# A change to a kernel

A Trainium2 kernel in raw Bass. Each change is traced through the code before it is run; then its result is given, and at the end why.

## The inputs

The reference program's inputs, by name, type and shape:

~~~text
x: float32 [4, 512, 512]
ctx_2048: float32 [4, 64, 512]
mask_BxS2_ik0: int32 [4, 64]
g_xattn: float32 [1]
g_ffn: float32 [1]
L0_xattn_Wq: float32 [512, 512]
L0_xattn_bq: float32 [512]
L0_xattn_Wk: float32 [512, 512]
L0_xattn_bk: float32 [512]
L0_xattn_Wv: float32 [512, 512]
L0_xattn_bv: float32 [512]
L0_xattn_Wo: float32 [512, 512]
L0_xattn_bo: float32 [512]
L0_xattn_ln_gamma: float32 [512]
L0_xattn_ln_beta: float32 [512]
L0_xattn_residual_scale: float32 []
L0_ffn_gate_weight: float32 [8, 512]
L0_ffn_gate_up_proj: float32 [8, 2048, 512]
L0_ffn_down_proj: float32 [8, 512, 1024]
~~~

## The kernel

This version passes the check below. Parts that the changes do not touch are left out, as marked.

~~~python
import concourse.bass as bass
from concourse import mybir
from contextlib import ExitStack
ALU = mybir.AluOpType
ACT = mybir.ActivationFunctionType
AX = mybir.AxisListType
F32 = mybir.dt.float32
F32R = mybir.dt.float32r
I32 = mybir.dt.int32
F16 = mybir.dt.float16
P = 128
H = 512
KC = H // P
NB = 4
S = 512
TT = S // P
NT = NB * TT
TOK = NB * S
T = 64
CT = (NB + 1) * T
NH, HD = 16, 32
PAIRS = NH // 2
E = 8
I = 1024
TOPK = 2
GU = 4
DH = 2
# ... lines 28 to 31 left out
SLOTT = MAXT + 3
EPS = 1e-5
INV_SCALE = float(HD) ** -0.5
CLIP = 50.0 / INV_SCALE
NEG_BIG = -3.0e38
# ... lines 37 to 42 stand in the diff
        def sb(name, shape, dt=F32, scope=st):
            return scope.enter_context(nc.sbuf_tensor(name, shape, dt))
        def sem(name):
            return st.enter_context(nc.semaphore(name))
        bank = [st.enter_context(nc.psum_tensor(f"bank{i}", [P, 512], F32)) for i in range(8)]
# ... lines 48 to 73 left out
        pa = ExitStack()
        o_un = sb("o_un", [P, KC, S], F32, pa)
        sc = sb("sc", [P, 2, S], F32, pa)
        ex = sb("ex", [P, 2, S], F32, pa)
        o_hi = sb("o_hi", [P, KC, S], F32R, pa)
        o_lo = sb("o_lo", [P, KC, S], F32R, pa)
# ... lines 80 to 86 left out
        xt_hi = sb("xt_hi", [P, KC, S], F32R, pa)
        xt_lo = sb("xt_lo", [P, KC, S], F32R, pa)
        q_hi = sb("q_hi", [P, KC, S], F32R, pa)
        q_lo = sb("q_lo", [P, KC, S], F32R, pa)
# ... lines 91 to 94 left out
        ex_hi = sb("ex_hi", [P, RING, S], F32R, pa)
        ex_lo = sb("ex_lo", [P, RING, S], F32R, pa)
        ht = sb("ht", [P, 2, KC, P], F32, pa)
        k_all = sb("k_all", [P, KC, NB * T], F32, pa)
        crs = ExitStack()
        c_raw = sb("c_raw", [P, KC, CT], F32, crs)
        crs.close()
        v_all = sb("v_all", [P, NB + 1, H], F32, pa)
        kbd_hi = sb("kbd_hi", [P, KC, P], F32R, pa)
# ... lines 104 to 117 stand in the diff
        bcol = sb("bcol", [P, 2, KC], F32, pa)
        lim = sb("lim", [P, NB], F32, pa)
        mask_sb = sb("mask_sb", [P, NB], I32, pa)
        st_a = sb("st_a", [P, TT, 6], F32, pa)
# ... lines 122 to 179 left out
        base = sb("base", [P, E], F32, pr)
# ... lines 181 to 187 left out
        def f32(ap):
            return ap.bitcast(F32)
        wload = [sem(f"attn_weights{w}_loaded") for w in range(4)]
        cload, xload, rload, crload, setup = (sem(n) for n in
            ("constants_loaded", "x_loaded", "residual_loaded", "context_loaded", "pool_setup"))
        gates_ready, w_hi_done, w_lo_done = sem("gates_ready"), sem("attn_w_hi"), sem("attn_w_lo")
        dset, row_load = sem("vector_setup"), sem("bias_rows_loaded")
        wk_load = [sem(f"key_weight_chunk{k}_loaded") for k in range(1, KC)]
        wk_h, wk_l = sem("key_weight_hi"), sem("key_weight_lo")
        ln_bias, ln_stats, ln_mean, ln_var, ln_rstd, hs_done = (sem(n) for n in
            ("ln_bias", "ln_stats", "ln_mean", "ln_var", "ln_rstd", "hs_done"))
        xt_tr, xt_h, xt_l = sem("xt_transposed"), sem("xt_hi_done"), sem("xt_lo_done")
        c_h, c_l, kv_mm, kv_sb, k_h, k_l, v_h, v_l = (sem(n) for n in
            ("context_hi", "context_lo", "kv_product", "kv_biased", "k_hi_placed", "k_lo_placed",
             "v_hi_placed", "v_lo_placed"))
        q_mm, q_h, q_l = sem("q_product"), sem("q_hi_done"), sem("q_lo_done")
        s_mm, s_clip, s_exp, e_h, e_l = (sem(n) for n in
            ("scores_product", "scores_clipped", "exp_done", "exp_hi_done", "exp_lo_done"))
        pair_mm, o_ev, den_c, den_r, r_h, r_l, r_mm, o_nd, o_h, o_l = (sem(n) for n in
# ... lines 207 to 212 stand in the diff
        hstats, hmean, hvar, hrstd, hbias, h_done = (sem(n) for n in
            ("h_stats", "h_mean", "h_var", "h_rstd", "h_bias", "h_done"))
        bo_done = sem("delta_bias_split")
        h_tr, h_ev, lg_mm, lg_done = (sem(n) for n in ("h_transposed", "h_evacuated", "logits_product", "logits_done"))
        x1_store = [sem(f"x1_tile{t}_stored") for t in range(TT)]
        h_store = [sem(f"h_tile{t}_stored") for t in range(TT)]
        pad_store = sem("pad_rows_stored")
        entry, entry_tok = sem("slot_entries_placed"), sem("slot_entries_token")
        rt, rt_pool, rt_act, rt_pe = (sem(n) for n in ("routing_vector", "routing_pool", "routing_act", "routing_product"))
        slots, cw_ready, cw_store = sem("slots_ready"), sem("combine_weights_ready"), sem("combine_weights_stored")
        w_next, w_moved = sem("slot_weights_taken"), sem("slot_weights_moved")
        tables = sem("tables_ready")
        raw_in = [sem(f"raw_piece{p}_loaded") for p in range(GU + DH)]
        gu_hi, gu_split, dn_h, dn_split = (sem(n) for n in ("gu_hi_done", "gu_split_done", "down_hi_done", "down_split_done"))
        idx_g, idx_s, gath, scat = (sem(n) for n in ("gather_index", "scatter_index", "rows_gathered", "rows_scattered"))
        gt_tr, gt_h, gt_l = sem("slot_rows_transposed"), sem("slot_rows_hi"), sem("slot_rows_lo")
        gu_mm, silu_done, hid_done, hd_tr, hd_h, hd_l = (sem(n) for n in
            ("gate_up_product", "silu_done", "hidden_done", "hidden_transposed", "hidden_hi", "hidden_lo"))
        y_mm, y_ready, y_free = sem("down_product"), sem("y_ready"), sem("y_added")
        block = st.enter_context(nc.Block())
        def product3(eng, psum, a_hi, a_lo, b_hi, b_lo, n=KC, first=True, last=True):
            for k in range(n):
                for j, (a, b) in enumerate(((a_hi, b_hi), (a_hi, b_lo), (a_lo, b_hi))):
                    mm = eng.matmul(psum, a(k), b(k), start=(first and k == 0 and j == 0),
                                    stop=(last and k == n - 1 and j == 2))
            return mm
        k_bank = (bank[0], bank[1], bank[6], bank[7])
        LAST = NB - 1
        tail_bank = (bank[4], bank[5], bank[6], bank[7])
# ... lines 242 to 251 left out
        def _(sp):
# ... lines 253 to 291 left out
            for t in range(TT):
                sp.wait_ge(x1_store[t], 16 * (NB + 1))
                sp.wait_ge(h_store[t], 16 * (NB + 1))
# ... lines 295 to 308 left out
        def _(dve):
# ... lines 310 to 313 left out
            dve.tensor_tensor(c_lo[:, :, :], c_raw[:, :, :], f32(c_hi[:, :, :]), ALU.subtract).then_inc(c_l, 1)
            def split_weight(w):
                hi, lo = (a.rearrange("p k n -> p (k n)") for a in weight_halves[w])
                dve.wait_ge(w_hi_done, w)
                if w == 3:
                    dve.scalar_tensor_tensor(out=lo, in0=raw[:, w, :], scalar=tg[:, 2:3], in1=f32(hi),
                                             op0=ALU.mult, op1=ALU.subtract).then_inc(w_lo_done, 1)
                else:
                    dve.tensor_tensor(lo, raw[:, w, :], f32(hi), ALU.subtract).then_inc(w_lo_done, 1)
            def ln_statistics(n, tiles=range(TT)):
# ... lines 324 to 336 left out
                dve.tensor_scalar(mn_a[:, :], mv_a[:, :, 0], -1.0, None, ALU.mult)
                dve.tensor_scalar(ve_a[:, :], mv_a[:, :, 1], EPS, None, ALU.add).then_inc(ln_var, 1)
            def x_low(n, k):
                dve.wait_ge(xt_h, n * KC + k + 1)
                dve.tensor_tensor(xt_lo[:, k, :], bank[k % 2][:, :], f32(xt_hi[:, k, :]),
                                  ALU.subtract).then_inc(xt_l, 1)
            def q_low(n, m):
                dve.wait_ge(q_h, n * KC + m + 1)
                dve.scalar_tensor_tensor(out=q_lo[:, m, :], in0=bank[2 + m % 2][:, :], scalar=bcol[:, 0, m:m + 1],
                                         in1=f32(q_hi[:, m, :]), op0=ALU.add, op1=ALU.subtract).then_inc(q_l, 1)
            def k_low(n):
                for g in range(4):
                    r = slice(g * HD, g * HD + HD)
                    c = slice((g % 2) * T, (g % 2) * T + T)
                    dve.wait_ge(k_h, n * 4 + g + 1)
                    dve.tensor_tensor(kbd_lo[r, :, c], k_all[r, :, bass.ds(n * T, T)], f32(kbd_hi[r, :, c]),
                                      ALU.subtract).then_inc(k_l, 1)
            def v_low(n):
                for i in range(4):
                    q, g = i // 2, i % 2
                    r = slice(g * T, g * T + T)
# ... lines 358 to 371 stand in the diff
                dve.tensor_tensor(o_un[:, m, :], bank[m % 2][:, :], o_un[:, m, :], ALU.mult).then_inc(o_nd, 1)
            def update_and_residual(n, u, r, last=False):
                delta = None if u is None else tail_bank[u] if last else bank[2 + u % 2]
                if r is not None:
                    dve.wait_ge(dgam, n * TT + r + 1)
                    dve.wait_ge(drstd, n * TT + r + 1)
                    if last:
                        dve.wait_ge(last_xb, r + 1)
                        dve.wait_ge(x1_store[r], 16 * NB)
                    else:
                        dve.wait_ge(xb_done, n * TT + r + 1)
                    dve.scalar_tensor_tensor(out=xr[:, r, :], in0=dh[:, r, :], scalar=rs[:, r:r + 1],
                                             in1=(xs if last else xr)[:, r, :],
                                             op0=ALU.mult, op1=ALU.add).then_inc(x1_done, 1)
                    dve.wait_ge(x1_done, n * TT + r + 1)
                    dve.bn_stats(st6h[:, r, :], xr[:, r, :]).then_inc(hstats, 1)
                if u is not None:
                    dve.wait_ge(d_mm, n * TT + u + 1)
                    dve.bn_stats(st6[:, u, :], delta[:, :]).then_inc(dstats, 1)
                if r is not None:
# ... lines 392 to 394 left out
                if r is not None:
                    dve.wait_ge(hmean, n * TT + r + 1)
                    dve.tensor_scalar(veh[:, r:r + 1], mvh[:, r, 1:2], EPS, None, ALU.add).then_inc(hvar, 1)
                if u is not None:
# ... lines 399 to 404 left out
                    dve.scalar_tensor_tensor(out=dh[:, u, :], in0=delta[:, :], scalar=mv[:, u, 0:1],
                                             in1=rows[:, 2, :], op0=ALU.subtract, op1=ALU.mult).then_inc(dgam, 1)
# ... lines 407 to 410 left out
            def clip(b, s, first=False):
                dve.wait_ge(s_mm, b * PAIRS + s + 1)
                if not first:
                    dve.wait_ge(s_exp, b * PAIRS + s - 1)
# ... lines 415 to 459 left out
            for k in range(KC):
                dve.wait_ge(wk_h, k + 1)
                dve.tensor_tensor(wk_lo[:, k, :], raw[:, 0, k * H:(k + 1) * H], f32(wk_hi[:, k, :]),
                                  ALU.subtract).then_inc(wk_l, 1)
# ... lines 464 to 467 left out
            dve.tensor_scalar(lim[:, :], mask_sb[:, :], 0.5, 2.0 * CLIP, ALU.is_gt, ALU.mult).then_inc(dset, 1)
            dve.wait_ge(kv_mm, 1)
            for m in range(KC):
                kb = dve.tensor_scalar(k_all[:, m, :], k_bank[m][:, 0:NB * T], bcol[:, 1, m:m + 1], None, ALU.add)
# ... lines 472 to 474 left out
            def v_bias(i, places):
                dve.wait_ge(kv_mm, i + 2)
                for place in places:
                    dve.tensor_tensor(v_all[:, place, :], bank[2 + (place - 1) % NB][:, :], rows[:, 0, :],
                                      ALU.add).then_inc(kv_sb, 1)
            dve.wait_ge(row_load, 16)
            v_bias(0, (NB, 0))
# ... lines 482 to 497 left out
            dve.wait_ge(gates_ready, 1)
            dve.tensor_scalar(rows[:, 1, :], rows[:, 1, :], tg[:, 2:3], None, ALU.mult).then_inc(dset, 1)
            dve.tensor_scalar(rows[:, 2:4, :], rows[:, 2:4, :], tg[:, 0:1], None, ALU.mult).then_inc(dset, 1)
# ... lines 501 to 507 stand in the diff
            dve.wait_ge(bo_done, 2)
            dve.tensor_tensor(bo_two[LO_ROW:LO_ROW + 1, :], rows[LO_ROW:LO_ROW + 1, 1, :],
# ... lines 510 to 517 stand in the diff
                dve.wait_ge(o_h, LAST * KC + m + 1)
                dve.tensor_tensor(o_lo[:, m, 0:S // 2], o_un[:, m, 0:S // 2], f32(o_hi[:, m, 0:S // 2]),
                                  ALU.subtract).then_inc(o_l, 1)
            batch(0, False, True)
# ... lines 522 to 524 left out
                normalise(LAST - 1, m)
            clip(LAST, 2)
            clip(LAST, 3)
            update_and_residual(LAST - 1, 0, None)
# ... lines 529 to 535 stand in the diff
                first_half_low(m - 1)
            first_half_low(KC - 1)
            for m in range(KC):
                normalise_half(1, m)
# ... lines 540 to 542 left out
            for t in range(TT + 1):
                update_and_residual(LAST, t if t < TT else None, t - 1 if t > 0 else None, last=True)
            for t in range(TT):
                keep_logits(NB - 1, t)
            def split_lo(dst, hi, p, done):
                dve.tensor_tensor(dst.rearrange("p k n -> p (k n)"), raw[:, p, :],
                                  f32(hi.rearrange("p k n -> p (k n)")), ALU.subtract).then_inc(done, 1)
# ... lines 550 to 563 left out
            def choose(c, lg, m):
                link(dve.tensor_reduce(m[:, :, 0], lg, AX.X, ALU.max))
                link(dve.tensor_tensor(eq[:, :, :], lg, bc(m[:, :, :]), ALU.is_equal))
                link(dve.scalar_tensor_tensor(out=tmp3[:, :, :], in0=eq[:, :, :], scalar=-float(E),
                                              in1=iota_e[:, :, :], op0=ALU.mult, op1=ALU.add))
# ... lines 569 to 630 left out
            dve.tensor_tensor(gt_lo[:, :, :].rearrange("p k n -> p (k n)"), bank[6][:, :],
                              f32(gt_hi[:, :, :].rearrange("p k n -> p (k n)")), ALU.subtract).then_inc(gt_l, 1)
# ... lines 633 to 636 left out
            with dve.Fori(0, used) as g:
                expert = dve.value_load(tile_tab[0:1, bass.ds(g, 1), 0:1].rearrange("p a b -> p (a b)"), min_val=0, max_val=E - 1)
                last = dve.value_load(tile_tab[0:1, bass.ds(g, 1), 1:2].rearrange("p a b -> p (a b)"), min_val=0, max_val=1)
                first = dve.value_load(tile_tab[0:1, bass.ds(g, 1), 2:3].rearrange("p a b -> p (a b)"), min_val=0, max_val=1)
                def hidden_lo(p):
                    dve.wait_ge(hd_h, g * GU + p + 1)
                    dve.tensor_tensor(hd_lo[:, 2 * p:2 * p + 2, :].rearrange("p k n -> p (k n)"),
                                      bank[4 + p % 2][:, 0:256],
                                      f32(hd_hi[:, 2 * p:2 * p + 2, :].rearrange("p k n -> p (k n)")),
                                      ALU.subtract).then_inc(hd_l, 1)
# ... lines 647 to 652 left out
                with dve.If(first):
                    down_lo(0)
                for p in range(GU):
                    dve.wait_ge(silu_done, g * GU + p + 1)
                    dve.tensor_tensor(hid[:, p, :], silu[:, p, :], bank[p][:, 256:512], ALU.mult).then_inc(hid_done, 1)
                    if p >= 2:
                        hidden_lo(p - 2)
                    if p < 2:
                        with dve.If(last):
                            next_lo(p)
                    if p == 1:
                        with dve.If(first):
# ... lines 665 to 668 left out
                dve.tensor_tensor(gt_lo[:, :, :].rearrange("p k n -> p (k n)"), bank[6][:, :],
                                  f32(gt_hi[:, :, :].rearrange("p k n -> p (k n)")), ALU.subtract).then_inc(gt_l, 1)
                with dve.If(last):
                    next_lo(2)
                    next_lo(3)
        @block.gpsimd
        def _(pool):
            pool.memset(ident[:, :], 0.0).then_inc(setup, 1)
            pool.wait_ge(setup, 1)
# ... lines 678 to 698 stand in the diff
            pool.dma_start(pad_cw, f32(kbd_hi[:, 0, 0:E])).then_inc(pad_store, 16)
            def ln_inverse(n):
                pool.wait_ge(ln_var, n + 1)
                pool.tensor_tensor(rs_a[:, :], ve_a[:, :], mhalf[:, :], ALU.pow).then_inc(ln_rstd, 1)
                pool.wait_ge(ln_rstd, n + 1)
                pool.tensor_tensor(nm_a[:, :], mn_a[:, :], rs_a[:, :], ALU.mult).then_inc(ln_bias, 1)
            def o_low(n, m):
                pool.wait_ge(o_h, n * KC + m + 1)
                pool.tensor_tensor(o_lo[:, m, :], o_un[:, m, :], f32(o_hi[:, m, :]), ALU.subtract).then_inc(o_l, 1)
# ... lines 708 to 713 left out
            def inverse_h(n, t):
# ... lines 715 to 718 left out
                pool.tensor_scalar(nmh[:, t:t + 1], mvh[:, t, 0:1], rsh[:, t:t + 1], -1.0,
                                   ALU.mult, ALU.mult).then_inc(hbias, 1)
            def ex_low(b, s):
                pool.wait_ge(e_h, b * PAIRS + s + 1)
                pool.tensor_tensor(ex_lo[:, s % RING, :], ex[:, s % 2, :], f32(ex_hi[:, s % RING, :]),
                                   ALU.subtract).then_inc(e_l, 1)
            def batch(b, back, front):
# ... lines 726 to 733 left out
                if front:
# ... lines 735 to 748 left out
                if back:
                    inverse_delta(b - 1, 3)
                    inverse_h(b - 1, 2)
                    inverse_h(b - 1, 3)
# ... lines 753 to 759 stand in the diff
                          allow_small_or_imprecise_dtypes=True).then_inc(rt_pool, 1)
            pattern(iota_e[:, :, :], [[0, NT], [1, E]], -E, 0)
            pattern(iota_e2[:, :, :], [[0, NT], [1, E]], -2 * E, 0)
            pattern(iota_n[:, :, :], [[0, E], [P, 16]], 0, 0)
            pattern(iota_tile[:, :], [[1, SLOTT]], 0, 0)
            pattern(iota_p[:, :], [[1, P]], 0, 0)
            pattern(tok1[:, :], [[P, NT]], 1, 1)
            pattern(pidx[:, :], [[0, 1]], TOK + 1, 1)
# ... lines 768 to 771 left out
            pool.affine_select(out=upper[:, :], in_=upper[:, :], compare_op=ALU.is_gt, fill=0.0,
                               base=0, pattern=[[1, P]], channel_multiplier=-1).then_inc(rt_pool, 1)
            pool.affine_select(out=tri[:, :, :], in_=tri[:, :, :], compare_op=ALU.is_ge, fill=0.0,
                               base=0, pattern=[[1, E], [-1, E]], channel_multiplier=0).then_inc(rt_pool, 1)
# ... lines 776 to 798 left out
            for m in range(KC):
                pool.wait_ge(o_h, NT + m + 1)
                pool.tensor_tensor(o_lo[:, m, S // 2:S], o_un[:, m, S // 2:S], f32(o_hi[:, m, S // 2:S]),
                                   ALU.subtract).then_inc(o_l2, 1)
# ... lines 803 to 817 left out
            pool.tensor_tensor(w_oh[:, :, :, :], oh[:, :, :, :], wk[:, :, :].unsqueeze(3).to_broadcast(NE4),
                               ALU.mult).then_inc(rt_pool, 1)
# ... lines 820 to 822 left out
            for t in range(NT):
                pool.tensor_scalar(tok_tile[:, 1, t, :], iota_tile[:, :], tile_f[:, 1, t:t + 1], tok1[:, t:t + 1],
                                   ALU.is_equal, ALU.mult).then_inc(entry_tok, 1)
# ... lines 826 to 865 left out
            for t in range(TT):
                pool.wait_ge(x1_store[t], 16 * (NB + 1))
        @block.scalar
        def _(act):
# ... lines 870 to 875 left out
            act.activation(c_hi[:, :, :], c_raw[:, :, :], ACT.Copy).then_inc(c_h, 1)
            def split_weight(w):
                act.wait_ge(wload[w], 16)
                hi = weight_halves[w][0].rearrange("p k n -> p (k n)")
                if w == 3:
                    act.wait_ge(dset, 1)
                    act.activation(hi, raw[:, w, :], ACT.Copy, scale=tg[:, 2:3]).then_inc(w_hi_done, 1)
                else:
                    act.activation(hi, raw[:, w, :], ACT.Copy).then_inc(w_hi_done, 1)
            def normalise_x(n, tiles=range(TT)):
                act.wait_ge(ln_bias, n + 1)
                for t in tiles:
                    act.activation(hs[:, t, :], xs[:, t, :], ACT.Identity, scale=rs_a[:, t:t + 1],
                                   bias=nm_a[:, t:t + 1]).then_inc(hs_done, 1)
            def x_high(n, chunks=range(KC)):
                for k in chunks:
                    act.wait_ge(xt_tr, n * KC + k + 1)
                    act.activation(xt_hi[:, k, :], bank[k % 2][:, :], ACT.Copy).then_inc(xt_h, 1)
# ... lines 894 to 897 left out
            def k_high(n):
                for g in range(4):
                    r = slice(g * HD, g * HD + HD)
                    act.activation(kbd_hi[r, :, (g % 2) * T:(g % 2) * T + T], k_all[r, :, bass.ds(n * T, T)],
                                   ACT.Copy).then_inc(k_h, 1)
            def v_high(n):
                for i in range(4):
                    q, g = i // 2, i % 2
                    act.activation(vbd_hi[g * T:g * T + T, :, q, 2 * q + g, :], v_heads(n, q, g),
                                   ACT.Copy).then_inc(v_h, 1)
            def o_high(n, m):
                act.wait_ge(o_nd, n * KC + m + 1)
                act.activation(o_hi[:, m, :], o_un[:, m, :], ACT.Copy).then_inc(o_h, 1)
            def normalise_h(n, t):
                act.wait_ge(x1_done, n * TT + t + 1)
                act.wait_ge(hbias, n * TT + t + 1)
                act.activation(dh[:, t, :], xr[:, t, :], ACT.Identity, scale=rsh[:, t:t + 1],
                               bias=nmh[:, t:t + 1]).then_inc(h_done, 1)
            def h_copy(n, t, tail=False):
# ... lines 917 to 919 left out
                act.activation(ht[:, t % 2, :, :].rearrange("p k n -> p (k n)"), h_bank(t, tail)[:, :],
                               ACT.Copy).then_inc(h_ev, 1)
            def keep_logits(n, t):
                act.wait_ge(lg_mm, n * TT + t + 1)
                act.activation(logits[:, bass.ds(n * TT + t, 1), :].rearrange("p a e -> p (a e)"),
                               h_bank(t, False)[:, 0:E], ACT.Copy).then_inc(lg_done, 1)
            def exp_and_high(b, s, first=False):
                act.wait_ge(s_clip, b * PAIRS + s + 1)
                if not first:
                    act.wait_ge(e_l, b * PAIRS + s - 1)
                act.activation(ex[:, s % 2, :], sc[:, s % 2, :], ACT.Exp, scale=INV_SCALE).then_inc(s_exp, 1)
                act.wait_ge(s_exp, b * PAIRS + s + 1)
# ... lines 932 to 948 stand in the diff
                    act.wait_ge(e_l, b * PAIRS + s - 1)
                    act.activation(ex[:, s % 2, :], sc[:, s % 2, :], ACT.Exp, scale=INV_SCALE).then_inc(s_exp, 1)
                    act.wait_ge(s_exp, b * PAIRS + s + 1)
                    if s >= RING or back:
                        act.wait_ge(pair_mm, b * PAIRS + s - RING + 1)
                    act.activation(ex_hi[:, s % RING, :], ex[:, s % 2, :], ACT.Copy).then_inc(e_h, 1)
# ... lines 955 to 988 stand in the diff
                if not back:
# ... lines 990 to 1003 stand in the diff
                    q_high(b + 1, 1)
                    v_high(b + 1)
                    exp_and_high(b + 1, 0)
                    exp_and_high(b + 1, 1)
# ... lines 1008 to 1010 left out
                if front:
# ... lines 1012 to 1015 left out
                if front:
# ... lines 1017 to 1019 left out
            for k in range(KC):
                act.wait_ge(wk_load[k - 1] if k else wload[0], 16)
                act.activation(wk_hi[:, k, :], raw[:, 0, k * H:(k + 1) * H], ACT.Copy).then_inc(wk_h, 1)
            split_weight(1)
            split_weight(2)
            act.wait_ge(cload, 64)
# ... lines 1026 to 1032 stand in the diff
            v_high(0)
            q_high(0, 0)
            q_high(0, 1)
            exp_and_high(0, 0, True)
# ... lines 1037 to 1042 left out
            def o_high_half(half):
                cols = slice(half * (S // 2), (half + 1) * (S // 2))
                act.wait_ge(d_mm, (LAST - 1 + half) * TT + 2 * (1 - half))
                for m in range(KC):
                    act.wait_ge(o_nd, (LAST + half) * KC + m + 1)
# ... lines 1048 to 1064 stand in the diff
            o_high_half(1)
            keep_logits(LAST - 1, 0)
            for t in range(1, TT):
                normalise_h(LAST - 1, t)
                h_copy(LAST - 1, t)
                keep_logits(LAST - 1, t)
            def split_hi(dst, p, done):
                act.activation(dst.rearrange("p k n -> p (k n)"), raw[:, p, :], ACT.Copy).then_inc(done, 1)
# ... lines 1073 to 1076 left out
            normalise_h(NB - 1, 0)
            first_gu(0)
            normalise_h(NB - 1, 1)
            h_copy(NB - 1, 0, tail=True)
            normalise_h(NB - 1, 2)
            h_copy(NB - 1, 1, tail=True)
            normalise_h(NB - 1, 3)
            h_copy(NB - 1, 2, tail=True)
            h_copy(NB - 1, 3, tail=True)
# ... lines 1086 to 1092 left out
            act.activation(gt_hi[:, :, :].rearrange("p k n -> p (k n)"), bank[6][:, :], ACT.Copy).then_inc(gt_h, 1)
            act.activation(w_nxt[:, :], xg[:, H:H + 1], ACT.Copy).then_inc(w_next, 1)
            act.wait_ge(w_next, 1)
            act.activation(w_cur[:, :], w_nxt[:, :], ACT.Copy).then_inc(w_moved, 1)
            used = act.value_load(n_tiles[0:1, 0:1], min_val=1, max_val=MAXT)
            act.preload_act_table(ACT.Silu)
            with act.Fori(0, used) as g:
                expert = act.value_load(tile_tab[0:1, bass.ds(g, 1), 0:1].rearrange("p a b -> p (a b)"), min_val=0, max_val=E - 1)
                last = act.value_load(tile_tab[0:1, bass.ds(g, 1), 1:2].rearrange("p a b -> p (a b)"), min_val=0, max_val=1)
                first = act.value_load(tile_tab[0:1, bass.ds(g, 1), 2:3].rearrange("p a b -> p (a b)"), min_val=0, max_val=1)
                def hidden_hi(p):
                    act.wait_ge(hd_tr, g * GU + p + 1)
                    act.activation(hd_hi[:, 2 * p:2 * p + 2, :].rearrange("p k n -> p (k n)"),
                                   bank[4 + p % 2][:, 0:256], ACT.Copy).then_inc(hd_h, 1)
# ... lines 1107 to 1128 left out
                act.activation(gt_hi[:, :, :].rearrange("p k n -> p (k n)"), bank[6][:, :], ACT.Copy).then_inc(gt_h, 1)
                act.wait_ge(w_moved, g + 1)
                act.activation(w_nxt[:, :], xg[:, bass.ds(expert + last + H, 1)], ACT.Copy).then_inc(w_next, 1)
# ... lines 1132 to 1136 left out
                act.activation(y_sb[:, :], bank[7][:, :], ACT.Copy, scale=w_cur[:, 0:1]).then_inc(y_ready, 1)
                act.wait_ge(y_ready, g + 2)
                act.wait_ge(w_next, g + 2)
                act.activation(w_cur[:, :], w_nxt[:, :], ACT.Copy).then_inc(w_moved, 1)
        @block.tensor
        def _(pe):
            pe.sem_inc(y_ready, 1)
            pe.wait_ge(setup, 2)
# ... lines 1145 to 1155 left out
            def q_product(n, m):
                if m == 0:
                    pe.wait_ge(xt_l, n * KC + KC)
                product3(pe, bank[2 + m % 2][:, :],
                         lambda k: w_hi[:, 0, k, m * P:(m + 1) * P], lambda k: w_lo[:, 0, k, m * P:(m + 1) * P],
                         lambda k: xt_hi[:, k, :], lambda k: xt_lo[:, k, :]).then_inc(q_mm, 1)
            def scores(b, m):
# ... lines 1163 to 1165 left out
                else:
                    pe.wait_ge(s_clip, b * PAIRS + 2 * m)
                for j, (k_, q_) in enumerate(((kbd_hi, q_hi), (kbd_hi, q_lo), (kbd_lo, q_hi))):
                    for half in range(2):
                        r = slice(half * 64, half * 64 + 64)
                        mm = pe.matmul(bank[4 + half][:, :], k_[r, m, :], q_[r, m, :], start=(j == 0), stop=(j == 2))
                        if j == 2:
                            mm.then_inc(s_mm, 1)
            def pv(b, s, back):
                m, j = s // 2, s % 2
# ... lines 1176 to 1205 stand in the diff
                for k in range(KC):
                    if t == 0:
                        pe.wait_ge(o_l, n * KC + k + 1)
                    mm = product3(pe, bank[2 + t % 2][:, :],
                                  lambda _: o_hi[:, k, t * P:(t + 1) * P], lambda _: o_lo[:, k, t * P:(t + 1) * P],
# ... lines 1211 to 1226 stand in the diff
                    pe.wait_ge(o_l2, KC)
                for k in range(KC):
                    if t == 0:
                        pe.wait_ge(o_l, LAST * KC + k + 1)
                    mm = product3(pe, tail_bank[t][:, :],
                                  lambda _: o_hi[:, k, t * P:(t + 1) * P], lambda _: o_lo[:, k, t * P:(t + 1) * P],
                                  lambda _: w_hi[:, 1, k, :], lambda _: w_lo[:, 1, k, :],
                                  n=1, first=(k == 0), last=False)
                pe.matmul(tail_bank[t][:, :], two_rows[:, :], bo_two[:, :], start=False, stop=True).then_inc(d_mm, 1)
# ... lines 1236 to 1242 left out
            def router(n, t, tail=False):
                pe.wait_ge(h_ev, n * TT + t + 1)
                for k in range(KC):
                    mm = pe.matmul(h_bank(t, tail)[:, 0:E], ht[:, t % 2, k, :], gate_w[:, k, :],
                                   start=(k == 0), stop=(k == KC - 1))
                mm.then_inc(lg_mm, 1)
# ... lines 1249 to 1254 left out
            def batch(b, back, front):
# ... lines 1256 to 1299 left out
                if back:
                    if front:
# ... lines 1302 to 1305 left out
                if front:
# ... lines 1307 to 1313 left out
                if front:
# ... lines 1315 to 1319 left out
                if front:
# ... lines 1321 to 1326 left out
            for k in range(KC):
                pe.wait_ge(wk_l, k + 1)
                for m in range(KC):
                    mm = product3(pe, k_bank[m][:, 0:NB * T], lambda _: wk_hi[:, k, m * P:(m + 1) * P],
# ... lines 1331 to 1337 stand in the diff
                product3(pe, bank[2 + n][:, :], lambda k: c_hi[:, k, two], lambda k: c_lo[:, k, two],
                         lambda k: wv_hi[:, k, :], lambda k: wv_lo[:, k, :]).then_inc(kv_mm, 1)
                if i >= 2:
                    if i == 2:
# ... lines 1342 to 1348 left out
            pe.wait_ge(kv_sb, 2 + NB + 1)
# ... lines 1350 to 1364 left out
            pv(LAST, 3, True)
            scores(LAST, 3)
            o_product(LAST - 1, 1)
            for s in range(4, PAIRS):
# ... lines 1369 to 1377 stand in the diff
                last_o_product(t)
                router(LAST - 1, t)
            for t in range(TT):
                h_transposes(NB - 1, t, tail=True)
                if t >= 1:
                    router(NB - 1, t - 1, tail=True)
            router(NB - 1, TT - 1, tail=True)
# ... lines 1385 to 1390 left out
            for s in range(1, NT + 1):
                mm = pe.matmul(bank[0][:, s * E:width], ones[:, :], selv[:, 0:width - s * E],
                               start=False, stop=(s == NT), skip_group_check=True)
            mm.then_inc(rt_pe, 1)
            stay_busy(16, bank[7])
            for c in range(TOPK):
                for t in range(NT):
# ... lines 1398 to 1400 left out
                    mm = pe.matmul(bank[2][:, 0:SLOTT], oh_place[:, c, t, :], tok_tile[:, c, t, :],
                                   start=(c == 0 and t == 0), stop=(c == TOPK - 1 and t == NT - 1))
            mm.then_inc(rt_pe, 1)
# ... lines 1404 to 1413 left out
            with pe.Fori(0, used) as g:
# ... lines 1415 to 1421 left out
                def down(c):
# ... lines 1423 to 1428 left out
                    mm = product3(pe, bank[7][:, :], lambda k: hd_hi[:, c, :], lambda k: hd_lo[:, c, :],
                                  lambda k: dn_hi[:, c // 4, c % 4, :], lambda k: dn_lo[:, c // 4, c % 4, :],
                                  n=1, first=(c == 0), last=(c == IC - 1))
                    if c == IC - 1:
                        mm.then_inc(y_mm, 1)
# ... lines 1434 to 1450 left out
def kernel(x, ctx_2048, mask_BxS2_ik0, g_xattn, g_ffn, L0_xattn_Wq, L0_xattn_bq, L0_xattn_Wk, L0_xattn_bk,
# ... lines 1452 to 1468 left out
    dn = np.asarray(L0_ffn_down_proj).reshape(E, H, DH, 4, P).transpose(0, 2, 4, 3, 1)
# ... lines 1470 to 1481 left out
~~~

## The check

Each version is built for the chip and then run in the instruction-level simulator with its race detector on. The run must end, and the outputs must be finite and agree with the reference within bounds. A version can fail by a data race, a semaphore race, a deadlock, NaN or inf, wrong values, a read of memory that it has not written, or a refusal by the build. The simulator fills memory that was never written with NaN and refuses most reads of bytes that still belong to an earlier tile.

## Change 1, to the kernel above

~~~diff
--- before.py
+++ after.py
@@ -37,6 +37,7 @@
 HW = H + E
 LO_ROW = 32
 RING = 4
+SUMS = 8
 def flamingo_gated_block(nc, x, ctx_t, mask, w_attn, b_cols, b_rows, gates, gate_t, w_exp, out):
     st = ExitStack()
     with st:
@@ -104,14 +105,13 @@
         kbd_lo = sb("kbd_lo", [P, KC, P], F32R, pa)
         vbd_hi = sb("vbd_hi", [P, KC, 2, 4, HD], F32R, pa)
         vbd_lo = sb("vbd_lo", [P, KC, 2, 4, HD], F32R, pa)
-        hsel = sb("hsel", [P, P + NH], F32R, pa)
         two_rows = sb("two_rows", [P, P], F32R, pa)
         bo_two = sb("bo_two", [P, H], F32R, pa)
-        bsel = sb("bsel", [P, 2, KC, 4, HD], F32R, pa)
-        ones_s = sb("ones_s", [LO_ROW + NH, KC, 4, HD], F32, pa)
-        den = sb("den", [LO_ROW + NH, S // 2], F32, pa)
-        rden = sb("rden", [LO_ROW + NH, S // 2], F32, pa)
-        r_two = sb("r_two", [P, S // 2], F32R, pa)
+        bsel = sb("bsel", [P, KC, 4, HD], F32R, pa)
+        ones_s = sb("ones_s", [SUMS, KC, 2, HD], F32, pa)
+        den = sb("den", [LO_ROW + SUMS, S], F32, pa)
+        rden = sb("rden", [LO_ROW + SUMS, S], F32, pa)
+        r_two = sb("r_two", [P, S], F32R, pa)
         xs = sb("xs", [P, TT, H], F32, pa)
         hs = sb("hs", [P, TT, H], F32, pa)
         rows = sb("rows", [P, 4, H], F32, pa)
@@ -207,6 +207,7 @@
             ("pair_product", "context_copied", "sums_copied", "sums_inverted", "inverse_hi", "inverse_lo",
              "inverse_spread", "context_normalised", "o_hi_done", "o_lo_done"))
         o_l2, last_xb = sem("o_lo_second_half_done"), sem("last_x_with_beta")
+        even_ev = sem("even_pair_copied")
         d_mm, dstats, dmean, dvar, drstd, dgam, xb_done, x1_done = (sem(n) for n in
             ("delta_product", "delta_stats", "delta_mean", "delta_var", "delta_rstd",
              "delta_gamma", "x_with_beta", "x1_done"))
@@ -358,14 +359,16 @@
                     dve.wait_ge(v_h, n * 4 + i + 1)
                     dve.tensor_tensor(vbd_lo[r, :, q, 2 * q + g, :], v_heads(n, q, g),
                                       f32(vbd_hi[r, :, q, 2 * q + g, :]), ALU.subtract).then_inc(v_l, 1)
-            def invert_sums(n):
+            def invert_sums(n, half=None):
+                count = n + 1 + (half or 0)
+                cols = slice(0, S) if half is None else slice(half * (S // 2), (half + 1) * (S // 2))
+                hi, lo = slice(0, LO_ROW + SUMS), slice(2 * LO_ROW, 3 * LO_ROW + SUMS)
                 dve.wait_ge(den_c, n + 1)
-                dve.reciprocal(rden[:, :], den[:, :]).then_inc(den_r, 1)
-                dve.wait_ge(den_r, n + 1)
-                dve.tensor_scalar(r_two[0:LO_ROW + NH, :], rden[:, :], 1.0, None, ALU.mult).then_inc(r_h, 1)
-                dve.wait_ge(r_h, n + 1)
-                dve.tensor_tensor(r_two[2 * LO_ROW:3 * LO_ROW + NH, :], rden[:, :], f32(r_two[0:LO_ROW + NH, :]),
-                                  ALU.subtract).then_inc(r_l, 1)
+                dve.reciprocal(rden[:, cols], den[:, cols]).then_inc(den_r, 1)
+                dve.wait_ge(den_r, count)
+                dve.tensor_scalar(r_two[hi, cols], rden[:, cols], 1.0, None, ALU.mult).then_inc(r_h, 1)
+                dve.wait_ge(r_h, count)
+                dve.tensor_tensor(r_two[lo, cols], rden[:, cols], f32(r_two[hi, cols]), ALU.subtract).then_inc(r_l, 1)
             def normalise(n, m):
                 dve.wait_ge(r_mm, n * KC + m + 1)
                 dve.wait_ge(o_ev, n * KC + m + 1)
@@ -501,7 +504,7 @@
             q_low(0, 2)
             q_low(0, 3)
             dve.wait_ge(dset, 5)
-            dve.wait_ge(setup, 22)
+            dve.wait_ge(setup, 23)
             dve.tensor_scalar(bo_two[0:1, :], rows[0:1, 1, :], 1.0, None, ALU.mult).then_inc(bo_done, 1)
             dve.tensor_scalar(bo_two[LO_ROW:LO_ROW + 1, :], rows[LO_ROW:LO_ROW + 1, 1, :], 1.0, None,
                               ALU.mult).then_inc(bo_done, 1)
@@ -510,8 +513,8 @@
                               f32(bo_two[LO_ROW:LO_ROW + 1, :]), ALU.subtract).then_inc(bo_done, 1)
             def normalise_half(half, m):
                 cols = slice(half * (S // 2), (half + 1) * (S // 2))
+                dve.wait_ge(r_mm, (LAST + half) * KC + m + 1)
                 if half == 0:
-                    dve.wait_ge(r_mm, LAST * KC + m + 1)
                     dve.wait_ge(o_ev, NT)
                 dve.tensor_tensor(o_un[:, m, cols], tail_bank[m][:, cols], o_un[:, m, cols], ALU.mult).then_inc(o_nd, 1)
             def first_half_low(m):
@@ -529,7 +532,8 @@
             for s in range(4, PAIRS):
                 clip(LAST, s)
             update_and_residual(LAST - 1, 1, 0)
-            invert_sums(LAST)
+            invert_sums(LAST, 0)
+            invert_sums(LAST, 1)
             normalise_half(0, 0)
             for m in range(1, KC):
                 normalise_half(0, m)
@@ -678,21 +682,25 @@
             pool.affine_select(out=ident[:, :], in_=ident[:, :], compare_op=ALU.not_equal, fill=1.0,
                                base=0, pattern=[[-1, P]], channel_multiplier=1).then_inc(setup, 1)
             pool.memset(mhalf[:, :], -0.5).then_inc(setup, 1)
-            for tile in (kbd_hi, kbd_lo, vbd_hi, vbd_lo, hsel, two_rows, bo_two, bsel, r_two):
+            for tile in (kbd_hi, kbd_lo, vbd_hi, vbd_lo, two_rows, bo_two, bsel, r_two):
                 pool.memset(f32(tile[:]), 0.0).then_inc(setup, 1)
             pool.memset(ones_s[:, :, :, :], 1.0).then_inc(setup, 1)
             pool.memset(den[:, :], 1.0).then_inc(setup, 1)
-            pool.wait_ge(setup, 14)
-            for g in range(2):
-                pool.memset(f32(hsel[g * T:g * T + T, NH - 2 + g:NH - 1 + g]), 1.0).then_inc(setup, 1)
+            pool.wait_ge(setup, 13)
+            flat = f32(vbd_hi[:]).rearrange("p m j a d -> p (m j a d)")
+            for j in range(2):
+                for g in range(2):
+                    at = j * P + (1 - j) * T + SUMS - 2 + g
+                    pool.memset(flat[g * T:g * T + T, at:at + 3 * (2 * P - 2) + 1:2 * P - 2], 1.0).then_inc(setup, 1)
             for i, row in enumerate((0, LO_ROW, 2 * LO_ROW, 3 * LO_ROW)):
-                pool.wait_ge(setup, 16 + i)
-                pool.affine_select(out=bsel[row:row + NH, i % 2, :, :, :], in_=ones_s[0:NH, :, :, :],
+                j = i % 2
+                pool.wait_ge(setup, 17 + i)
+                pool.affine_select(out=bsel[row:row + SUMS, :, 2 * j:2 * j + 2, :], in_=ones_s[:, :, :, :],
                                    compare_op=ALU.is_equal,
-                                   fill=0.0, base=0, pattern=[[-4, KC], [-1, 4], [0, HD]],
+                                   fill=0.0, base=2 - SUMS, pattern=[[2, KC], [-1, 2], [0, HD]],
                                    channel_multiplier=1).then_inc(setup, 1)
             for i, row in enumerate((0, LO_ROW)):
-                pool.wait_ge(setup, 20 + i)
+                pool.wait_ge(setup, 21 + i)
                 pool.memset(f32(two_rows[row:row + 1, :]), 1.0).then_inc(setup, 1)
             pool.dma_start(out_rows[NT], f32(kbd_hi[:, :, :]).rearrange("p k n -> p (k n)")).then_inc(pad_store, 16)
             pool.dma_start(h_rows[NT], f32(kbd_hi[:, :, :]).rearrange("p k n -> p (k n)")).then_inc(pad_store, 16)
@@ -753,7 +761,7 @@
                 if front:
                     ex_low(b + 1, 0)
                     ex_low(b + 1, 1)
-            pool.wait_ge(setup, 22)
+            pool.wait_ge(setup, 23)
             ln_inverse(0)
             def pattern(ap, pat, base_, cm):
                 pool.iota(ap, pattern=pat, base=base_, channel_multiplier=cm,
@@ -932,17 +940,20 @@
                 if not first:
                     act.wait_ge(pair_mm, b * PAIRS + s - RING + 1)
                 act.activation(ex_hi[:, s % RING, :], ex[:, s % 2, :], ACT.Copy).then_inc(e_h, 1)
-            def o_copy(b, m, back):
-                act.wait_ge(pair_mm, b * PAIRS + 2 * m + 2)
-                if back:
+            def pair_copy(b, s, back):
+                m, j = s // 2, s % 2
+                own, free, last = j * T, (1 - j) * T, SUMS - 2 * m
+                act.wait_ge(pair_mm, b * PAIRS + s + 1)
+                if s == 0 and back:
+                    act.wait_ge(den_r, b)
+                sums = act.activation(den[j * LO_ROW:j * LO_ROW + last, :], bank[6 + j][free:free + last, :], ACT.Copy,
+                                      scale=1.0 + 1e-8)
+                if s == PAIRS - 1:
+                    sums.then_inc(den_c, 1)
+                if j == 0 and back:
                     act.wait_ge(o_l, (b - 1) * KC + m + 1)
-                act.activation(o_un[:, m, :], bank[6][:, :], ACT.Copy).then_inc(o_ev, 1)
-            def copy_sums(b):
-                act.wait_ge(pair_mm, b * PAIRS + PAIRS)
-                for half in range(2):
-                    dn = act.activation(den[half * LO_ROW:half * LO_ROW + NH, :],
-                                        bank[7][0:NH, half * (S // 2):(half + 1) * (S // 2)], ACT.Copy, scale=1.0 + 1e-8)
-                dn.then_inc(den_c, 1)
+                act.activation(o_un[own:own + T, m, :], bank[6 + j][own:own + T, :],
+                               ACT.Copy).then_inc(o_ev if j else even_ev, 1)
             def batch(b, back, front):
                 def exps(s):
                     act.wait_ge(s_clip, b * PAIRS + s + 1)
@@ -955,34 +966,39 @@
                 if back:
                     for m in range(KC):
                         o_high(b - 1, m)
-                    o_copy(b, 0, back)
-                exps(2)
-                if not back:
-                    o_copy(b, 0, back)
-                exps(3)
-                exps(4)
-                if not back:
-                    o_copy(b, 1, back)
-                exps(5)
-                if back:
-                    o_copy(b, 1, back)
-                if front:
+                    pair_copy(b, 0, back)
+                    exps(2)
+                    exps(3)
+                    pair_copy(b, 1, back)
+                    pair_copy(b, 2, back)
+                    exps(4)
+                    exps(5)
+                    pair_copy(b, 3, back)
                     normalise_x(b + 1)
-                if back:
+                    pair_copy(b, 4, back)
                     normalise_h(b - 1, 0)
-                else:
+                    x_high(b + 1, range(0, 2))
+                    normalise_h(b - 1, 1)
+                    pair_copy(b, 5, back)
+                    x_high(b + 1, range(2, KC))
                     exps(6)
                     exps(7)
-                if front:
+                else:
+                    exps(2)
+                    pair_copy(b, 0, back)
+                    exps(3)
+                    pair_copy(b, 1, back)
+                    exps(4)
+                    pair_copy(b, 2, back)
+                    exps(5)
+                    pair_copy(b, 3, back)
+                    normalise_x(b + 1)
+                    exps(6)
+                    pair_copy(b, 4, back)
+                    exps(7)
                     x_high(b + 1, range(0, 2))
-                if back:
-                    normalise_h(b - 1, 1)
-                o_copy(b, 2, back)
-                if front:
+                    pair_copy(b, 5, back)
                     x_high(b + 1, range(2, KC))
-                if back:
-                    exps(6)
-                    exps(7)
                 if front:
                     act.wait_ge(s_mm, b * PAIRS + PAIRS)
                     k_high(b + 1)
@@ -990,14 +1006,15 @@
                     split_weight(3)
                 if back:
                     h_copy(b - 1, 0)
+                pair_copy(b, 6, back)
+                if back:
                     normalise_h(b - 1, 2)
                 if front:
                     q_high(b + 1, 0)
                 if back:
                     h_copy(b - 1, 1)
                     keep_logits(b - 1, 0)
-                copy_sums(b)
-                o_copy(b, 3, back)
+                pair_copy(b, 7, back)
                 if back:
                     normalise_h(b - 1, 3)
                 if front:
@@ -1026,7 +1043,7 @@
             act.activation(tg[:, 0:2], gsc[:, 0:2], ACT.Tanh).then_inc(gates_ready, 1)
             normalise_x(0)
             x_high(0)
-            act.wait_ge(setup, 22)
+            act.wait_ge(setup, 23)
             act.wait_ge(pad_store, 48)
             act.wait_ge(kv_sb, 5)
             k_high(0)
@@ -1048,17 +1065,20 @@
                     act.activation(o_hi[:, m, cols], o_un[:, m, cols], ACT.Copy).then_inc(o_h, 1)
             for m in range(KC):
                 o_high(LAST - 1, m)
-            o_copy(LAST, 0, True)
+            pair_copy(LAST, 0, True)
             exp_and_high(LAST, 2)
+            pair_copy(LAST, 1, True)
             exp_and_high(LAST, 3)
             exp_and_high(LAST, 4)
-            o_copy(LAST, 1, True)
+            pair_copy(LAST, 2, True)
+            pair_copy(LAST, 3, True)
             exp_and_high(LAST, 5)
             exp_and_high(LAST, 6)
+            pair_copy(LAST, 4, True)
             exp_and_high(LAST, 7)
-            o_copy(LAST, 2, True)
-            copy_sums(LAST)
-            o_copy(LAST, 3, True)
+            pair_copy(LAST, 5, True)
+            pair_copy(LAST, 6, True)
+            pair_copy(LAST, 7, True)
             normalise_h(LAST - 1, 0)
             h_copy(LAST - 1, 0)
             o_high_half(0)
@@ -1176,30 +1196,20 @@
                 pe.wait_ge(e_l, b * PAIRS + s + 1)
                 if s == 0:
                     pe.wait_ge(v_l, b * 4 + 4)
-                if j == 0 and (m >= 1 or back):
-                    pe.wait_ge(o_ev, b * KC + m)
-                if s == 0 and back:
-                    pe.wait_ge(den_c, b)
-                product3(pe, bank[6][:, :],
+                if m >= 1 or back:
+                    pe.wait_ge(o_ev if j else even_ev, b * KC + m)
+                product3(pe, bank[6 + j][:, :],
                          lambda k: vbd_hi[:, m, j, :, :].rearrange("p a d -> p (a d)"),
                          lambda k: vbd_lo[:, m, j, :, :].rearrange("p a d -> p (a d)"),
-                         lambda k: ex_hi[:, s % RING, :], lambda k: ex_lo[:, s % RING, :], n=1, first=(j == 0), last=(j == 1))
-                at = NH - 2 - 2 * s
-                for a, e_ in enumerate((ex_hi, ex_lo)):
-                    mm = pe.matmul(bank[7][:, :], hsel[:, at:at + P], e_[:, s % RING, :],
-                                   start=(s == 0 and a == 0), stop=(s == PAIRS - 1 and a == 1))
-                mm.then_inc(pair_mm, 1)
+                         lambda k: ex_hi[:, s % RING, :], lambda k: ex_lo[:, s % RING, :], n=1).then_inc(pair_mm, 1)
             def spread(n, m):
                 if m == 0:
                     pe.wait_ge(r_l, n + 1)
                     pe.wait_ge(lg_done, n * TT + TT)
                 if m >= 2:
                     pe.wait_ge(o_nd, n * KC + m - 1)
-                for half in range(2):
-                    cols = slice(half * (S // 2), (half + 1) * (S // 2))
-                    mm = pe.matmul(bank[m % 2][:, cols], bsel[:, half, m, :, :].rearrange("p a d -> p (a d)"), r_two[:, :],
-                                   start=True, stop=True)
-                mm.then_inc(r_mm, 1)
+                pe.matmul(bank[m % 2][:, :], bsel[:, m, :, :].rearrange("p a d -> p (a d)"), r_two[:, :],
+                          start=True, stop=True).then_inc(r_mm, 1)
             def o_product(n, t):
                 if t >= 2:
                     pe.wait_ge(dgam, n * TT + t - 1)
@@ -1211,16 +1221,14 @@
                                   lambda _: w_hi[:, 1, k, :], lambda _: w_lo[:, 1, k, :],
                                   n=1, first=(k == 0), last=False)
                 pe.matmul(bank[2 + t % 2][:, :], two_rows[:, :], bo_two[:, :], start=False, stop=True).then_inc(d_mm, 1)
-            def last_spread():
-                pe.wait_ge(r_l, NB)
+            def last_spread(half):
+                cols = slice(half * (S // 2), (half + 1) * (S // 2))
+                pe.wait_ge(r_l, NB + half)
                 pe.wait_ge(s_clip, NB * PAIRS)
                 pe.wait_ge(o_ev, NT)
                 for m in range(KC):
-                    for half in range(2):
-                        cols = slice(half * (S // 2), (half + 1) * (S // 2))
-                        mm = pe.matmul(tail_bank[m][:, cols], bsel[:, half, m, :, :].rearrange("p a d -> p (a d)"), r_two[:, :],
-                                       start=True, stop=True)
-                    mm.then_inc(r_mm, 1)
+                    pe.matmul(tail_bank[m][:, cols], bsel[:, m, :, :].rearrange("p a d -> p (a d)"), r_two[:, cols],
+                              start=True, stop=True).then_inc(r_mm, 1)
             def last_o_product(t):
                 pe.wait_ge(o_nd, NT + t + 1)
                 if t == 2:
@@ -1331,7 +1339,7 @@
                                   lambda _: wk_lo[:, k, m * P:(m + 1) * P], lambda _: c_hi[:, k, 0:NB * T],
                                   lambda _: c_lo[:, k, 0:NB * T], n=1, first=(k == 0), last=(k == KC - 1))
             mm.then_inc(kv_mm, 1)
-            pe.wait_ge(setup, 22)
+            pe.wait_ge(setup, 23)
             pe.wait_ge(w_lo_done, 1)
             for i, n in enumerate(V_ORDER):
                 two = slice(n * T, n * T + 2 * T)
@@ -1369,9 +1377,10 @@
                 pv(LAST, s, True)
             o_product(LAST - 1, 2)
             h_transposes(LAST - 1, 0)
-            last_spread()
+            last_spread(0)
             o_product(LAST - 1, 3)
             router(LAST - 1, 0)
+            last_spread(1)
             last_o_product(0)
             for t in range(1, TT):
                 h_transposes(LAST - 1, t)
~~~

### Trace

1. The diff, in order.
- Constant `SUMS = 8`.
- `hsel` goes; `bsel` and `ones_s` shrink; `den`, `rden`, `r_two` widen to S.
- New semaphore `even_ev`.
- `invert_sums` gains a half.
- `setup` targets go from 22 to 23.
- `normalise_half` waits on `r_mm` per half.
- Pool setup writes ones into `vbd_hi` and rebuilds `bsel`.
- `pair_copy` replaces `o_copy` and `copy_sums`, and the ACT order changes.
- `pv` uses `bank[6 + j]`, and the sums matmuls go.
- `spread` becomes one matmul per m.
- `last_spread` is split into two calls around `o_product(LAST - 1, 3)` and `router`.

2. Space per partition. `hsel` gives back 576 bytes, `bsel` 2048 and `ones_s` 1024. `den`, `rden` and `r_two` take 1024 more each, 3072 in all. The total falls by 576 bytes.

3. Do the setup counts agree? ident gives 2, `mhalf` 3, eight tiles 11, `ones_s` 12, `den` 13, matching `pool.wait_ge(setup, 13)`. Four memsets give 17, four selects 21, two row memsets 23. The waits 17+i and 21+i fit, and every consumer asks for 23.

4. Where do the ones land? `at = j * P + (1 - j) * T + SUMS - 2 + g`, with step 254 against an m stride of 256. For m = 0, j = 0, g = 0 the column is 64+6 = 70; for m = 1 it is 68; for m = 3 it is 64. For j = 1 the columns are 6, 4, 2, 0. These lie in the 64 columns that `v_high` and `v_low` never write, since those write only `2 * q + g`. `vbd_lo` is zero there, so `product3` adds ex_hi + ex_lo over the partition group g. The sums are right.

5. Does `den` collect them? At m = 0, `last` = 8: rows 0..7 are written, rows 6 and 7 holding the sums. At m = 1, rows 0..5 are written, with sums at 4 and 5; at m = 3, rows 0 and 1. No later copy touches a finished row, and all zeros are overwritten by the end. Rows 8..31 keep the memset 1.0, so no reciprocal meets zero. Starting partitions are 0, 32 and 64.

6. Does `bsel` match? The condition p - 6 + 2m - a = 0 gives p = 6 - 2m + a, the row from step 5. Rows 0 and 64 serve j = 0, rows 32 and 96 serve j = 1; `r_two` hi covers 0..39 and lo 64..103. The unselected rows of `bsel` are zero, so the 1.0 rows add nothing.

7. Are `den` rewrites ordered against its reader? At s = 0 with back, ACT waits `den_r` >= b, and `invert_sums(b - 1)` raises it to b. `o_high(b - 1, m)` earlier on ACT already needs the normalised values, so that wait cannot block anything new. `den_c` rises on the s = 7 sums copy, last in ACT's strict FIFO queue.

8. Are banks 6 and 7 protected during pairs? `pv` waits `o_ev if j else even_ev` >= b*KC+m. For b = 1, m = 0 that is 4, the four even or odd copies of batch 0. For LAST, m = 3 it is 15, the m = 2 copy. The `o_un` copy follows the sums copy on ACT, so both reads are done. `o_un` is overwritten after `o_l`, and `normalise` waits on `o_ev`, which follows the even copy.

9. Can the new ACT order hang? In the tail, pv 2 needs copy 0 and exp 2; pv 3 needs copy 1 and exp 3; pv 5 needs copy 3 and exp 5; pv 7 needs copy 5 and exp 7. ACT issues them in a matching order, and exp 4 needs only `pair_mm` 1 of the batch. PE's order inside `batch` is left out (lines 1256 to 1299); no printed line makes a cycle.

10. The counts of the split tail. `invert_sums(LAST, 0)` takes `den_r`, `r_h` and `r_l` to 4, half 1 to 5. `last_spread(0)` waits r_l >= 4, `last_spread(1)` r_l >= 5. `r_mm` reaches 16 after half 0 and 20 after half 1; `normalise_half` waits 13..16, then 17..20. The counts are consistent. The columns of `r_two` and `rden` are disjoint.

11. Is PE ordered against DVE in the tail banks? `last_spread(1)` writes `tail_bank[m][:, 256:512]`, banks 4 to 7. DVE's `normalise_half(0, m)` reads `tail_bank[m][:, 0:256]`, the same banks, all partitions. DVE's order is `invert_sums(LAST, 0)`, `invert_sums(LAST, 1)`, then `normalise_half(0, 0)`. So r_l = 5 comes before any of those reads. PE's waits in `last_spread(1)` are r_l >= 5, `s_clip` >= 32 and `o_ev` >= 16; none follows a `normalise_half`.

12. Do the PE instructions in between supply the order? `o_product(LAST - 1, 3)` waits dgam >= 10, raised by `update_and_residual(LAST - 1, 1, 0)`, which DVE issues before the inversions. `router(LAST - 1, 0)` waits h_ev >= 9, from ACT's `h_copy(LAST - 1, 0)`, which stands before `o_high_half(0)` and does not depend on `o_nd` of this batch's tail. So no chain runs from the DVE read of bank 4 to the PE write of bank 4, nor for banks 5 to 7. For m = 3 the read stands behind `first_half_low(1)`, which waits on ACT, so it may come quite late.

13. Did the old form have this exposure? The old loop wrote both column halves before one `r_mm` increment, so no PE write into that bank remained when DVE read. The next PE write, `last_o_product(t)`, waits o_nd >= 17 + t, after DVE's half 1 read. That protection does not reach the new half 1 spread.

14. Does it matter that columns are disjoint? The Trainium skill's PSUM page says a TensorE write and a VectorE read on the same bank and quadrant collide even at disjoint columns, and that the guard must be by bank. The half 1 `start=True` clears bits, not data, so half 0 values would otherwise survive.

15. Weighing. Sums, selectors, setup counts and pair banks close. The remaining fault is the unordered PE write into banks 4 to 7 beside DVE's half 0 reads. It is a missing order on every schedule, though `o_product` usually puts time between them. A bank conflict report is the likeliest outcome; a detector that compares only bytes would let it pass.

Verdict before the run: it fails with a data race (chance of passing: 36 in 100).

### Result

The version failed with a data race.

~~~text
PsumBankConflict: PSUM bank conflict (core 0): PE WRITE(bank4) and the earlier DVE READ(bank4) both use PSUM bank 4, partitions 0-31, and nothing orders them: the earlier instruction is DVE instruction #265 and engine PE is only synchronized with DVE instructions through #264.
Prior Instruction I-819 : DVE TensorTensor wait:S[context_copied]>=16 out=[dt.float32@o_un_set:[[2048, 128], [1, 256]]] in=[dt.float32@bank4_set:[[512, 128], [1, 256]], dt.float32@o_un_set:[[2048, 128], [1, 256]]] op=AluOpType.mult  update:S[context_normalised]++1
Current Instruction I-3288 :  PE Matmult wait:S[context_copied]>=16 out=[dt.float32@bank4_set+256:[[512, 128], [1, 256]]] in=[dt.float32r@r_two_set+256:[[512, 128], [1, 256]], dt.float32r@bsel_set:[[512, 128], [1, 128]]] start_tensor_calc=True stop_tensor_calc=True tile_size=(128, 128) tile_position=(0, 0)  update:S[inverse_spread]++1
~~~

## Trying a fix

Step 11 found this fault. I-3288 is the half 1 matmul of `last_spread(1)` into `bank4_set+256`; I-819, DVE #265, is the half 0 read in `normalise_half(0, 0)`. PE knows DVE only through #264, just before that read, so each bank needs a wait on its own `o_nd`.

~~~diff
--- before.py
+++ after.py
@@ -1228,4 +1228,6 @@
                 pe.wait_ge(o_ev, NT)
                 for m in range(KC):
+                    if half == 1:
+                        pe.wait_ge(o_nd, LAST * KC + m + 1)
                     pe.matmul(tail_bank[m][:, cols], bsel[:, m, :, :].rearrange("p a d -> p (a d)"), r_two[:, cols],
                               start=True, stop=True).then_inc(r_mm, 1)
~~~

The targets 13 to 16 are exactly the half 0 increments of `o_nd`, so all four banks are covered. The wait for m = 3 needs `first_half_low(1)`, hence ACT's `o_high_half(0)`, which needs d_mm >= 10; PE issued that product earlier. Half 1 reads stay before `last_o_product` by o_nd >= 17 + t. No printed line closes a cycle. Lines left out and later stages that the first fault hid remain the risk. Chance of passing: 87 in 100.

The patched version passed the check.

The run confirms that the wait closes the reported conflict in the simulator; the patched version was not run on a chip. It cures the fault: the split inversion and spread stay, and bank m's half 1 matmul now always comes after that bank's half 0 read. "each bank needs a wait on its own `o_nd`" is too strong: one wait for 16 before the loop would also order all four, but later than the first three need.

## Why change 1 failed

Two engines' accesses to one PSUM bank and quadrant need an order between them even where their columns are disjoint. The rule comes from the Trainium skill's PSUM page. Before the change, both column halves of a bank were filled before its single `r_mm` increment, on which the DVE read waited.

A chip can be harmed: an overlap in time gives an error and mostly wrong read data. No chip run was made of the failing version.

The trace in hindsight. The forecast was right. Steps 11 and 12 decided it and hold. The result settles step 15's doubt whether the detector compares only bytes: it goes by bank and partitions.

Step 9 has one phrase that is false if taken for the whole of the waits, "exp 4 needs only `pair_mm` 1 of the batch". `exp_and_high` also waits `s_clip` >= b * PAIRS + 5, `e_l` >= b * PAIRS + 3 and `s_exp` >= b * PAIRS + 5. The deadlock check there also rested on the left-out PE order, as it said; the patched version keeps the new `pair_copy` order and passed. Step 3's "every consumer asks for 23" is too wide: `pe.wait_ge(setup, 2)` at the head of PE's code asks only for `ident`; the 23 holds for the four waits that the diff changes from 22. The other counts in steps 2, 3, 7, 8 and 10 recount as written.

To carry over. When a PSUM fill is split into column halves issued at different times, check that the second write is ordered, before or after, against any other engine's read of the first half, because the conflict is judged by bank and partitions, not by columns.
